# A change to a kernel

A Trainium2 kernel in raw Bass. Each change is traced through the code before it is run; then its result is given, and at the end why.

## The inputs

From the reference program:

~~~python
kernel_name = 'mk_metaformer_d4_conv_nhwc256_r4_af5ec4'
~~~

The reference program's inputs, by name, type and shape:

~~~text
x: float32 [8, 32, 32, 64]
L0_conv_in_proj_w: float32 [2, 296, 64]
L0_conv_conv_w: float32 [2, 160, 1, 4]
L0_conv_conv_b: float32 [2, 160]
L0_conv_dt_bias: float32 [2, 8]
L0_conv_A_log: float32 [2, 8]
L0_conv_D: float32 [2, 8]
L0_conv_norm_w: float32 [2, 128]
L0_conv_out_proj_w: float32 [2, 64, 128]
L0_ffn_Wr: float32 [64, 8]
L0_ffn_br: float32 [8]
L0_ffn_W1: float32 [8, 64, 64]
L0_ffn_b1: float32 [8, 64]
L0_ffn_g1: float32 [8, 64]
L0_ffn_be1: float32 [8, 64]
L0_ffn_m1: float32 [8, 64]
L0_ffn_v1: float32 [8, 64]
L0_ffn_W2: float32 [8, 64, 64]
L0_ffn_b2: float32 [8, 64]
L0_ffn_g2: float32 [8, 64]
L0_ffn_be2: float32 [8, 64]
L0_ffn_m2: float32 [8, 64]
L0_ffn_v2: float32 [8, 64]
L0_ffn_Wo: float32 [8, 64, 64]
L0_ffn_bo: float32 [8, 64]
L1_conv_accumulators: float32 [32, 32, 64, 64]
L1_ffn_gate_w: float32 [64, 8]
L1_ffn_gate_b: float32 [8]
L1_ffn_W1: float32 [8, 64, 128]
L1_ffn_b1: float32 [8, 128]
L1_ffn_W2: float32 [8, 128, 64]
L1_ffn_b2: float32 [8, 64]
L2_conv_accumulators: float32 [32, 32, 64, 64]
L2_ffn_U_i: float32 [64, 64]
L2_ffn_V_i: float32 [64, 64]
L2_ffn_b_i: float32 [64]
L2_ffn_U_f: float32 [64, 64]
L2_ffn_V_f: float32 [64, 64]
L2_ffn_b_f: float32 [64]
L2_ffn_U_c: float32 [64, 64]
L2_ffn_V_c: float32 [64, 64]
L2_ffn_b_c: float32 [64]
L2_ffn_U_o: float32 [64, 64]
L2_ffn_V_o: float32 [64, 64]
L2_ffn_b_o: float32 [64]
L3_conv_dw_kernel: float32 [7, 7, 64, 1]
L3_conv_bn_gamma: float32 [64]
L3_conv_bn_beta: float32 [64]
L3_conv_bn_mean: float32 [64]
L3_conv_bn_var: float32 [64]
L3_conv_wq: float32 [64, 64]
L3_conv_wk: float32 [64, 64]
L3_conv_wv: float32 [64, 64]
L3_conv_wo: float32 [64, 64]
L3_conv_attn_scale: float32 []
L3_ffn_router_w: float32 [8, 64]
L3_ffn_w1: float32 [8, 64, 64]
L3_ffn_b1: float32 [8, 64]
L3_ffn_w2: float32 [8, 64, 64]
L3_ffn_b2: float32 [8, 64]
~~~

## The kernel

This version passes the check below. Parts that the changes do not touch are left out, as marked.

~~~python
from contextlib import ExitStack
import numpy as np
import concourse.bass as bass
from concourse import mybir
P = 128
B, IMG, C = 8, 32, 64
NT = IMG
TT = IMG
J, B4 = 2, 4
NB, DI, DS, NH, HD = 2, 128, 16, 8, 16
ZD = DI + NH
XBC = DI + 2 * DS
PROJ = ZD + XBC
E = 8
KT = 7
PADI = IMG + KT - 1
LB = 8
NEG = -1.0
F32 = mybir.dt.float32
BF16 = mybir.dt.bfloat16
ALU = mybir.AluOpType
ACT = mybir.ActivationFunctionType
AX = mybir.AxisListType.X
PACK = [
    ("ident", 128, 128), ("triblk", 128, 128), ("strictblk", 128, 128), ("indblk", 128, 128),
    ("tri32", 128, 32), ("maskb", 128, 4),
]
for _b in range(NB):
    PACK += [(f"wzd{_b}", 64, ZD), (f"wxbc{_b}", 128, XBC), (f"taps{_b}", 128, 2 * XBC),
             (f"alog{_b}", 128, NH), (f"dskip{_b}", 128, NH), (f"normw{_b}", 128, 1), (f"wout{_b}", 128, 2 * C)]
BIASES = [(f"bias{_b}", 1, PROJ) for _b in range(NB)]
PACK += BIASES
FIRST = "wr"
PACK += [("wr", 64, E), ("f0w1", 64, E * 64), ("f0w2", 128, 512), ("f0wo", 128, 512)]
PACK += [(f"f0{_n}{_l}", 128, 4) for _l in (1, 2) for _n in ("b", "g", "be", "m", "v")]
PACK += [("m1gate", 64, E), ("m1w1", 64, E * 128), ("m1b1", 128, 8), ("m1w2", 128, 512)]
PACK += [("ugo", 65, 128), ("ui", 65, 64), ("vgo", 64, 128), ("vi", 64, 64)]
PACK += [("dw", 128, KT * KT), ("bng", 128, 1), ("bnb", 128, 1), ("bnm", 128, 1), ("bnv", 128, 1),
         ("wq", 64, 64), ("wk", 64, 64), ("wvT", 64, 64), ("wo3", 64, 64), ("ascale", 128, 1)]
PACK += [("m2gate", 64, E), ("m2w1", 64, E * 64), ("m2b1", 128, 4), ("m2w2", 128, 512)]
LATE_BIASES = [("br", 1, E), ("f0bo", 1, 512), ("m1gateb", 1, E), ("m1b2", 1, 512), ("m2gateb", 1, E), ("m2b2", 1, 512)]
PACK += LATE_BIASES
COL = {}
_at = 0
for _n, _r, _c in PACK:
    COL[_n] = (_r, _at, _c)
    _at += _c
NPACK = _at
NFIRST = COL[FIRST][1]
NBIAS0 = sum(_c for _, _, _c in BIASES)
NBIAS = NBIAS0 + sum(_c for _, _, _c in LATE_BIASES)
BCOL = {}
_at = 0
for _n, _r, _c in BIASES + LATE_BIASES:
    BCOL[_n] = _at
    _at += _c
DVE_A = 12
class Steps:
    def __init__(self, eng, sem, tile, per_tile):
        self.eng, self.sem, self.base, self.per, self.n = eng, sem, tile * per_tile, per_tile, 0
    def did(self, ins):
        ins.then_inc(self.sem, 1)
        self.n += 1
    def wait(self):
        self.eng.wait_ge(self.sem, self.base + self.n)
    def end(self):
        assert self.n == self.per, (self.sem, self.n, self.per)
def bc(ap, axis, n):
    ap = ap.unsqueeze(axis)
    shape = list(ap.shape)
    shape[axis] = n
    return ap.broadcast_to(shape)
def build(nc, x_in, pack_in, acc1_in, acc2_in, out):
    with ExitStack() as ctx:
        def resident(name, *shape):
            return ctx.enter_context(nc.sbuf_tensor(name, list(shape), F32))
        sems = {}
        phase = [""]
        def sem(name):
            if name not in sems:
                sems[name] = nc.alloc_semaphore(name=f"{phase[0]}{name}")
            return sems[name]
        def next_phase():
            nc.all_engine_barrier()
            nc.clear_and_free_semaphores(list(sems.values()))
            nc.all_engine_barrier()
            sems.clear()
            phase[0] += "n_"
        X = resident("X", P, NT, J, C)
        W = resident("W", P, NPACK)
        ident = W[:, COL["ident"][1]:COL["ident"][1] + 128]
        def w(name, c0=0, c1=None):
            r, at, c = COL[name]
            return W[0:r, at + c0:at + (c if c1 is None else c1)]
        def wb(name):
            r, at, c = COL[name]
            return bias3[:, BCOL[name]:BCOL[name] + c]
        bias3 = ctx.enter_context(nc.sbuf_tensor("bias3", [65, NBIAS], BF16))
        ones3 = ctx.enter_context(nc.sbuf_tensor("ones3", [65, P], BF16))
        wpair = resident("wpair", P, NB, 2, XBC)
        aneg = resident("aneg", P, NB, J, NH)
        dhalf = resident("dhalf", P, NB, J, NH)
        wout = resident("wout", P, NB, 2 * C)
        bn0s = resident("bn0s", P, 2, 4)
        bn0b = resident("bn0b", P, 2, 4)
        lwgo = resident("lwgo", 65, 128)
        lwi = resident("lwi", 65, 64)
        lvgo = resident("lvgo", 64, 128)
        lvi = resident("lvi", 64, 64)
        wr8 = resident("wr8", 64, E)
        bn3s = resident("bn3s", P, 1)
        bn3b = resident("bn3b", P, 1)
        wqs = resident("wqs", 64, 64)
        wvo = resident("wvo", 64, 64)
        epst = resident("epst", P, 4)
        tmp0 = resident("tmp0", P, 64)
        epss = resident("epss", P, J, 2)
        psA = ctx.enter_context(nc.psum_tensor("psA", [P, 2, 512], F32))
        psB = ctx.enter_context(nc.psum_tensor("psB", [P, 2, 512], F32))
        psC = ctx.enter_context(nc.psum_tensor("psC", [P, 2, 512], F32))
        psL = ctx.enter_context(nc.psum_tensor("psL", [P, 2, 512], F32))
        img = resident("img", P, B4, PADI, PADI)
        x6d = nc.dram_tensor("x6d", [B, IMG * IMG, C], F32)
        phase1 = ctx.enter_context(ExitStack())
        def sb(name, *shape):
            return phase1.enter_context(nc.sbuf_tensor(name, list(shape), F32))
        bpart = phase1.enter_context(nc.sbuf_tensor("bpart", [1, 3, NBIAS], BF16))
# ... lines 128 to 134 left out
        NSER = 7
# ... lines 136 to 151 left out
        def lnbuf(k):
            return dict(st=sb(f"{k}_st", P, J, 6), mv=sb(f"{k}_mv", P, J, 2), rs=sb(f"{k}_rs", P, J),
                        xn=sb(f"{k}_xn", P, J, C))
# ... lines 155 to 157 left out
        f_big = sb("f_big", P, J, E, C);
        c_ln = [lnbuf("c1"), lnbuf("c2")]
        c_mx = [sb(f"c_mx{k}", P, 2, J) for k in (0, 1)]
        c_e = [sb(f"c_e{k}", P, J, 2, C) for k in (0, 1)]
        c_eT = [sb(f"c_eT{k}", P, 2, B + 1, 16) for k in (0, 1)]
        c_r = [sb(f"c_r{k}", 64, J, 16) for k in (0, 1)]
        c_q = [sb(f"c_q{k}", 64, B, TT) for k in (0, 1)]
        c_l = [sb(f"c_l{k}", P, J, C) for k in (0, 1)]
        accb = [sb(f"accb{k}", P, 16, C) for k in (0, 1)]
        def moe_bufs(m, make, nch):
            return dict(ln={n: make(f"{m}_{n}", *sh) for n, sh in (("st", (P, J, 6)), ("mv", (P, J, 2)), ("rs", (P, J)), ("xn", (P, J, C)))},
                        xT=make(f"{m}_xT", 64, J * P), g=make(f"{m}_g", P, J, 14), mx=make(f"{m}_mx", P, J), sm=make(f"{m}_sm", P, J),
                        d=make(f"{m}_d", P, J, E), top=make(f"{m}_top", P, J, 8), rep=make(f"{m}_rep", P, J, 8),
                        rest=make(f"{m}_rest", P, J, 14), cw=make(f"{m}_cw", P, J, E), h=make(f"{m}_h", P, nch, 256),
                        big=make(f"{m}_big", P, J, E, C), red=make(f"{m}_red", P, J, C))
        mix1 = moe_bufs("m0", sb, 8)
        r_ln = lnbuf("r"); r_xT = sb("r_xT", 65, B, TT)
        r_wk = sb("r_wk", 64, 96); r_c3 = sb("r_c3", 64, 2, 24); r_tc = sb("r_tc", 64, LB)
        r_h = sb("r_h", 64, TT + 1, LB); r_hT = sb("r_hT", 64, B, TT)
        p_ln = lnbuf("p")
        pow_m = epst[:, 0:2]
        EPS = {1e-5: 0, 1e-6: 1}
        block_ctx = nc.Block()
        block = block_ctx.__enter__()
        def settle(eng):
            eng.sem_inc(sem("apart"), 1)
        def ln_vector(dve, k, buf, src, i1, s0, dup=False, out=None):
            yield s0
            settle(dve)
            for j in range(J):
                last = nc.vector.bn_stats(buf["st"][:, j, :], src[:, j, :])
            last.then_inc(sem(k + "_stats"), 1)
            dve.wait_ge(sem(k + "_stats"), i1)
            settle(dve)
            for j in range(J):
                last = nc.vector.bn_aggr(buf["mv"][:, j, :], buf["st"][:, j, :])
            last.then_inc(sem(k + "_var"), 1)
            yield s0 + 1
            dve.wait_ge(sem(k + "_rstd"), i1)
            for j in range(J):
                o = buf["xn"][:, j] if out is None else out[:, j]
                s = src[:, j, :]
                if dup:
# ... lines 201 to 203 left out
        def ln_pool(pool, k, buf, eps, i1):
            pool.wait_ge(sem(k + "_var"), i1)
            nc.gpsimd.tensor_tensor(buf["rs"][:, :], buf["mv"][:, :, 1], epss[:, :, EPS[eps]], ALU.add).then_inc(sem(k + "_vare"), 1)
            pool.wait_ge(sem(k + "_vare"), i1)
            nc.gpsimd.tensor_tensor(buf["rs"][:, :], buf["rs"][:, :], pow_m, ALU.pow).then_inc(sem(k + "_rstd"), 1)
        a_ln = dict(st=a_st, mv=a_mv, rs=a_rs)
        EXC, EXS, EXT = 0, 1, 2
        def mamba_pe(pe, i):
            for k in range(NB):
# ... lines 213 to 225 left out
                for j in range(J):
                    if j:
                        yield s0 + 3
                    hfl = hb[:, k].rearrange("p s b t -> p s (b t)")
                    nc.tensor.matmul(psA[:, j, 0:PROJ], ones3[:], wb(f"bias{k}"), start=True, stop=False)
                    nc.tensor.matmul(psA[:, j, 0:ZD], hfl[0:64, 0, j * P:(j + 1) * P], w(f"wzd{k}"), start=False, stop=False)
                    nc.tensor.matmul(psA[:, j, ZD:PROJ], hfl[:, 0, j * P:(j + 1) * P], wpair[:, k, 0, :], start=False, stop=False)
                    last = nc.tensor.matmul(psA[:, j, ZD:PROJ], hfl[:, 1, j * P:(j + 1) * P], wpair[:, k, 1, :], start=False, stop=True)
                last.then_inc(sem("a_zx"), 1)
                yield s0 + 6
# ... lines 236 to 291 left out
        def mamba_act(act, i):
            for k in range(NB):
# ... lines 294 to 302 left out
                nc.scalar.activation(a_u[:], a_abs[:], ACT.Exp).then_inc(sem("a_u"), 1)
                nc.scalar.activation(a_T[:], psA[:, :, 0:PROJ], ACT.Tanh, scale=0.5).then_inc(sem("a_T"), 1)
                yield s0 + 7
                act.wait_ge(sem("a_bct"), n)
# ... lines 307 to 329 left out
        def norm_dve(dve, i):
            yield 28
            if not (isinstance(i, int) and i == 0):
                dve.wait_ge(sem("a_feed"), i * 2)
            yield from ln_vector(dve, "a", a_ln, X[:, i], i + 1, 28, dup=True, out=a_xn)
        def mamba_dve(dve, i):
            for k in range(NB):
# ... lines 337 to 351 left out
                st.did(v.tensor_scalar(a_rx[:], raw, 0.0, None, ALU.max)); st.wait()
                v.scalar_tensor_tensor(a_abs[:], a_rx[:], -2.0, raw, ALU.mult, ALU.add).then_inc(sem("a_rx"), 1)
                dve.wait_ge(sem("a_hh"), n)
                v.tensor_copy(hb[64:128, k, 0, :, 0:1], hh[64:128, k, :, 2:3])
# ... lines 356 to 358 left out
                dve.wait_ge(sem("a_T"), n)
                v.scalar_tensor_tensor(a_S[:], a_T[:], 1.0, psA[:, :, 0:PROJ], ALU.add, ALU.mult).then_inc(sem("a_S"), 1)
                dve.wait_ge(sem("a_u"), n)
                s_, pq = a_t[:, 0], a_t[:, 1]
                st.did(v.tensor_scalar(pq, a_u[:], 2.0, None, ALU.add)); st.wait()
                st.did(v.reciprocal(a_t[:, 2], pq)); st.wait()
                st.did(v.tensor_tensor(s_, a_u[:], a_t[:, 2], ALU.mult)); st.wait()
# ... lines 366 to 368 left out
                flat = lambda t: t[:].rearrange("p a n -> p (a n)")
                st.did(v.tensor_tensor_scan(flat(a_h2), flat(a_h0), flat(a_h1), 0.0, ALU.mult, ALU.add)); st.wait()
                st.did(v.tensor_tensor(pq.rearrange("p j h -> p (j h)"), a_h2[:, :, NSER - 1], s1, ALU.mult)); st.wait()
                st.did(v.scalar_tensor_tensor(a_dt[:], pq, 2.0, a_rx[:], ALU.mult, ALU.add)); st.wait()
                st.did(v.tensor_tensor(a_a[:], a_dt[:], aneg[:, k], ALU.mult)); st.wait()
                v.tensor_tensor(a_dtm[:], bc(a_dt[:], 3, B4), bc(bc(w("maskb"), 1, NH), 1, J), ALU.mult)
# ... lines 375 to 396 left out
                dve.wait_ge(sem("a_sd"), n)
                v.tensor_tensor(state[:, k], a_sd[:], psA[0:64, 0, 0:256].rearrange("p (j d) -> p j d", j=J), ALU.add).then_inc(sem("a_yo"), 1)
                yield s0 + 12
                dve.wait_ge(sem("a_yo"), n)
                dve.wait_ge(sem("a_xd"), n)
                yf = a_y[:].rearrange("p j d -> p (j d)")
                st.did(v.tensor_tensor(yf, yf, a_xd[:].rearrange("p j d -> p (j d)"), ALU.add)); st.wait()
                yield s0 + 13
                dve.wait_ge(sem("a_yi"), n)
                st.did(v.tensor_tensor(yf, yf, a_yi[:].rearrange("p j d -> p (j d)"), ALU.add)); st.wait()
                v.tensor_tensor(a_y[:], a_y[:], a_S[:, :, 0:DI], ALU.mult).then_inc(sem("a_y"), 1)
                yield s0 + 15
# ... lines 409 to 417 left out
        def mamba_pool(pool, i):
            for k in range(NB):
# ... lines 420 to 442 left out
                settle(pool)
                g.tensor_scalar(a_r2[:], a_ss[:], 1.0 / DI, 4e-5, ALU.mult, ALU.add).then_inc(sem("a_r2e"), 1)
                pool.wait_ge(sem("a_r2e"), n)
                g.tensor_tensor(a_r2[:], a_r2[:], pow_m, ALU.pow).then_inc(sem("a_r2"), 1)
        def ffn0_pe(pe, i):
# ... lines 448 to 469 left out
            nc.tensor.matmul(psB[:, 0, 0:E], ones3[:], wb("br"), start=True, stop=False)
            nc.tensor.matmul(psB[:, 0, 0:E], f_fr[:].rearrange("p b t -> p (b t)"), wr8[:], start=False, stop=True).then_inc(sem("f_lg"), 1)
            yield 20
            pe.wait_ge(sem("f_w"), i1)
# ... lines 474 to 500 left out
        def ffn0_dve(dve, i):
# ... lines 502 to 507 left out
            st = Steps(dve, sem("f_steps"), i, 3)
            st.did(v.tensor_reduce(f_ft[:], f_xT[:].rearrange("p b t -> p t b"), AX, ALU.add)); st.wait()
            v.tensor_copy(f_fr[:], bc(f_ft[:], 1, B4)).then_inc(sem("f_feat"), 1)
            yield 17
# ... lines 512 to 522 left out
        def experts_pool(pool, i, k, big, s0, done):
            g = nc.gpsimd
            yield s0
            pool.wait_ge(sem(k + "_big"), i + 1)
            st = Steps(pool, sem(k + "_halves"), i, 3)
            for n in (4, 2, 1):
                st.did(g.tensor_tensor(big[:, :, 0:n], big[:, :, 0:n], big[:, :, n:2 * n], ALU.add)); st.wait()
            st.end()
            g.tensor_tensor(X[:, i], X[:, i], big[:, :, 0], ALU.add).then_inc(sem(done), 1)
        def prod_pe(pe, i, k, ps, s0):
            i1, c = i + 1, f"c{k}"
            yield s0 + 3
# ... lines 535 to 558 left out
            last.then_inc(sem(c + "_qT"), 1)
        def prod_act(act, i, k, ps, s0):
            i1, c = i + 1, f"c{k}"
            yield s0 + 2
# ... lines 563 to 573 left out
            act.wait_ge(sem(c + "_qT"), i1)
            nc.scalar.activation(c_l[k][:].rearrange("p j c -> p (j c)"), ps[:, 0, 0:P], ACT.Ln).then_inc(sem(c + "_l"), 1)
        def prod_dve(dve, i, k, ps, s0, before, done):
            i1, c = i + 1, f"c{k}"
            v = nc.vector
# ... lines 579 to 597 left out
        def x6_store(sp, i):
            yield 23
            sp.wait_ge(sem("x6_done"), i + 1)
            for j in range(J):
                sp.dma_start(x6d[j * B4:(j + 1) * B4, bass.ts(i, TT), :], X[:, i, j]).then_inc(sem("x6_out"), 16)
        def acc_load(sp, i, k, src):
            sp.dma_start(accb[k][:], src[i]).then_inc(sem(f"c{k}_acc"), 16)
        def acc_next(sp, i, k, src):
            yield 28
            if not (isinstance(i, int) and i == NT - 1):
                sp.wait_ge(sem(f"c{k}_mm"), i + 1)
                acc_load(sp, i + 1, k, src)
        def moe_pe(pe, i, m, u, ps, nch, names, before, s0=0):
            i1 = i + 1
            gate, gateb, w1, w2, b2 = names
# ... lines 613 to 647 left out
            last.then_inc(sem(m + "_y"), 1)
        def moe_act(act, i, m, u, ps, nch, b1, s0=0):
            i1 = i + 1
            yield 5
            act.wait_ge(sem(m + "_xT"), i1)
            nc.scalar.activation(u["xT"][:], ps[0:64, 0, 0:256], ACT.Copy).then_inc(sem(m + "_xTs"), 1)
            yield 7
            act.wait_ge(sem(m + "_ld"), i1)
            nc.scalar.activation(u["g"][:, :, 0:E], u["d"][:], ACT.Exp).then_inc(sem(m + "_p"), 1)
            for r in range(nch // 4):
                yield s0 + 10 + 3 * r
                act.wait_ge(sem(m + "_mm1"), i * (nch // 4) + (r + 1))
                for q in range(4):
                    e = r * 4 + q
                    last = nc.scalar.activation(u["h"][:, e], ps[:, q // 2, (q % 2) * 256:(q % 2 + 1) * 256], ACT.Gelu, bias=w(b1, e, e + 1))
                last.then_inc(sem(m + "_h"), 1)
        def moe_dve(dve, i, m, u, ps, x, before, done, renorm, s0=0):
            i1 = i + 1
            v = nc.vector
# ... lines 667 to 671 left out
            dve.wait_ge(sem(m + "_lg"), i1)
            st = Steps(dve, sem(m + "_steps"), i, 15 if renorm else 8)
            lg = ps[:, 1, 0:J * E].rearrange("p (j e) -> p j e", j=J)
            st.did(v.tensor_reduce(u["mx"][:], lg, AX, ALU.max)); st.wait()
            v.tensor_tensor(u["d"][:], lg, bc(u["mx"][:], 2, E), ALU.subtract).then_inc(sem(m + "_ld"), 1)
            yield s0 + 8
            dve.wait_ge(sem(m + "_p"), i1)
            p_ = u["g"][:, :, 0:E]
            st.did(v.tensor_reduce(u["sm"][:], p_, AX, ALU.add)); st.wait()
            st.did(v.reciprocal(u["sm"][:], u["sm"][:])); st.wait()
            st.did(v.tensor_tensor(p_, p_, bc(u["sm"][:], 2, E), ALU.mult)); st.wait()
# ... lines 683 to 692 left out
            if renorm:
                st.did(v.tensor_reduce(u["sm"][:], u["cw"][:], AX, ALU.add)); st.wait()
                st.did(v.tensor_scalar(u["sm"][:], u["sm"][:], 1e-12, None, ALU.max)); st.wait()
                st.did(v.reciprocal(u["mx"][:], u["sm"][:])); st.wait()
                st.did(v.tensor_tensor(u["cw"][:], u["cw"][:], bc(u["mx"][:], 2, E), ALU.mult)); st.wait()
            yield s0 + 19
            dve.wait_ge(sem(m + "_y"), i1)
            big = v.tensor_tensor(u["big"][:], ps[:].rearrange("p j (e c) -> p j e c", e=E), bc(u["cw"][:], 3, C), ALU.mult)
            if not renorm:
                big.then_inc(sem(m + "_big"), 1)
# ... lines 703 to 705 left out
            yield s0 + 20
            st.did(v.tensor_reduce(u["red"][:], u["big"][:].rearrange("p j e c -> p j c e"), AX, ALU.add)); st.wait()
            st.did(v.tensor_tensor(u["red"][:], u["red"][:], u["ln"]["xn"][:], ALU.add)); st.wait()
            st.end()
            v.tensor_tensor(x, x, u["red"][:], ALU.add).then_inc(sem(done), 1)
        def xproj_pe(pe, i, mixed):
            yield 21
            pe.wait_ge(sem("r_xn"), i + 1)
            pe.wait_ge(sem("x4_done"), mixed)
            settle(pe)
            for j in range(J):
                last = nc.tensor.transpose(psC[0:64, 1, j * P:(j + 1) * P], r_ln["xn"][:, j], ident)
            last.then_inc(sem("r_xT"), 1)
            yield 25
            pe.wait_ge(sem("r_xTs"), i + 1)
            settle(pe)
            yield 32
            pe.wait_ge(sem("r_hr"), i * TT + 1)
            ps = psL[:, 0, :].rearrange("p (t q b) -> p t q b", q=2, b=LB)
            xv = r_xT[:].rearrange("p b t -> p t b")
            nc.tensor.matmul(ps[:, :, 0], lwgo[:], xv, start=True, stop=False, skip_group_check=True)
            nc.tensor.matmul(ps[0:64, :, 1], lwi[:], xv, start=False, stop=False, skip_group_check=True).then_inc(sem("r_xp"), 1)
        def xproj_act(act, i):
            yield 22
            act.wait_ge(sem("r_xT"), i + 1)
            nc.scalar.activation(r_xT[0:64].rearrange("p b t -> p (b t)"), psC[0:64, 1, 0:256], ACT.Copy).then_inc(sem("r_xTs"), 1)
        def xproj_dve(dve, i):
            dve.wait_ge(sem("x5_done"), i + 2)
            yield from ln_vector(dve, "r", r_ln, X[:, i], i + 1, 18)
        TO = r_wk[:, 58:82:3]
        QT = TT // 4
        def lstm_pe(pe, i):
            pe.wait_ge(sem("r_xp"), i + 1)
            for t in range(TT):
                yield t - 0.5
                pe.wait_ge(sem("r_hr"), i * TT + (t + 1))
                h = r_h[:, t if t else TT]
                c = t * 2 * LB
                nc.tensor.matmul(psL[:, 0, c:c + LB], lvgo[:], h, start=False, stop=False, skip_group_check=True)
                nc.tensor.matmul(psL[0:64, 0, c + LB:c + 2 * LB], lvi[:], h, start=False, stop=False, skip_group_check=True)\
                    .then_inc(sem("r_z"), 1)
        def lstm_act(act, i):
            for t in range(TT):
                yield t - 0.5
                n = i * TT + (t + 1)
                c = t * 2 * LB
                act.wait_ge(sem("r_z"), n)
                o = r_wk[:, 2:2 + 84].rearrange("p (g x) -> p g x", x=28)[:, 0:2, 0:24:3]
                nc.scalar.activation(o, psL[0:64, 0, c:c + 2 * LB].rearrange("p (g b) -> p g b", b=LB), ACT.Tanh).then_inc(sem("r_gi"), 1)
                nc.scalar.activation(TO, psL[64:128, 0, c:c + LB], ACT.Tanh)
                yield t
                act.wait_ge(sem("r_c"), n)
                nc.scalar.activation(r_tc[:], r_c3[:, t % 2, 2::3], ACT.Tanh, scale=0.5).then_inc(sem("r_tc"), 1)
        def lstm_dve(dve, i):
            v = nc.vector
            for t in range(TT):
                yield t - 0.5
                n = i * TT + (t + 1)
                dve.wait_ge(sem("r_hc"), n)
                dve.wait_ge(sem("r_gi"), n)
                v.tensor_tensor_scan(r_c3[:, t % 2, :], r_wk[:, 0:24], r_wk[:, 30:54], 0.0, ALU.mult, ALU.add).then_inc(sem("r_c"), 1)
                yield t
                if t % QT == 0:
                    dve.wait_ge(sem("r_hT"), i * 4 + (t // QT + 1))
                dve.wait_ge(sem("r_tc"), n)
                v.scalar_tensor_tensor(r_h[:, t + 1], TO, 1.0, r_tc[:], ALU.add, ALU.mult).then_inc(sem("r_hr"), 1)
                dve.wait_ge(sem("r_hr"), n + 1)
                v.scalar_tensor_tensor(r_wk[:, 32:56:3], r_h[:, t + 1], 0.5, r_c3[:, t % 2, 2::3], ALU.mult, ALU.mult).then_inc(sem("r_hc"), 1)
        def lstm_pool(pool, i):
            for q in range(4):
                yield (22, 23, 26, 33)[q]
                pool.wait_ge(sem("r_hr"), i * TT + (QT * q + QT + 1))
                if q == 0:
                    pool.wait_ge(sem("p_hT"), i + 1)
                settle(pool)
                nc.gpsimd.tensor_copy(r_hT[:, :, QT * q:QT * q + QT].rearrange("p b t -> p t b"), r_h[:, QT * q + 1:QT * q + QT + 1])\
                    .then_inc(sem("r_hT"), 1)
        def post_pe(pe, i, mixed):
            yield 21
            pe.wait_ge(sem("r_hT"), i * 4 + 8)
            pe.wait_ge(sem("x4_done"), mixed)
            settle(pe)
            for j in range(J):
                last = nc.tensor.transpose(psC[:, 0, j * C:(j + 1) * C], r_hT[:, j * B4:(j + 1) * B4].rearrange("p b t -> p (b t)"),
                                           ident[0:64, 0:64])
            last.then_inc(sem("p_hT"), 1)
            yield 24
            pe.wait_ge(sem("p_xn"), i + 1)
            nc.tensor.transpose(psC[:, 1, 2 * P:3 * P], p_ln["xn"][:].rearrange("p j c -> p (j c)"), ident).then_inc(sem("p_xT"), 1)
            yield 25
            pe.wait_ge(sem("x6_free"), i + 1)
            settle(pe)
        def post_dve(dve, i):
            yield 22
            dve.wait_ge(sem("p_hT"), i + 2)
            for j in range(J):
                last = nc.vector.scalar_tensor_tensor(X[:, i, j], psC[:, 0, j * C:(j + 1) * C], 0.5, X[:, i, j], ALU.mult, ALU.add)
            last.then_inc(sem("x6_done"), 1)
            dve.wait_ge(sem("x6_done"), i + 1)
            yield from ln_vector(dve, "p", p_ln, X[:, i], i + 1, 22)
        def post_act(act, i):
            yield 24
            act.wait_ge(sem("p_xT"), i + 1)
            nc.scalar.activation(img[:, :, i + 3, 3:3 + IMG], psC[:, 1, 2 * P:3 * P].rearrange("p (b t) -> p b t", b=B4), ACT.Copy)\
                .then_inc(sem("x6_free"), 1)
        def at_slot(slot, step, *args):
            yield slot
            step(*args)
# ... lines 814 to 827 left out
        CREDITS = dict(x1_done=1, x3_done=1, x4_done=1, x5_done=1, r_hr=1, r_hc=1, r_hT=4, p_hT=1, a_halo=2)
        M1 = ("m1gate", "m1gateb", "m1w1", "m1w2", "m1b2")
        LAG = dict(post=-1, lstm=0, xproj=1, mix=2, ffn=3, mamba=4, norm=5)
        FIRST_FULL, LAST_FULL = 1, NT - 1 - LAG["norm"]
        def turns(eng, parts_of, late):
            def turn(i):
                has = (lambda k: 0 <= i + LAG[k] < NT) if isinstance(i, int) else (lambda k: True)
                weave([part(i + LAG[k] if LAG[k] else i) for k, part in parts_of(i) if has(k)])
            for i in range(-LAG["norm"], FIRST_FULL):
                if i == -LAG["ffn"]:
                    late()
                turn(i)
            with eng.Fori(FIRST_FULL, LAST_FULL + 1) as i:
                turn(i)
            for i in range(LAST_FULL + 1, NT + 1):
                turn(i)
        @block.sync
        def _(sp):
            sp.dma_start(W[:, 0:NFIRST], pack_in[:, 0:NFIRST]).then_inc(sem("w_in"), 16)
            sp.dma_start(X[:, 0:3], x_in[:, 0:3]).then_inc(sem("x_in"), 16)
            sp.dma_start(W[:, NFIRST:], pack_in[:, NFIRST:]).then_inc(sem("w_late"), 16)
            sp.dma_start(X[:, 3:], x_in[:, 3:]).then_inc(sem("x_late"), 16)
            acc_load(sp, 0, 0, acc1_in)
            acc_load(sp, 0, 1, acc2_in)
            turns(sp, lambda i: [
                ("post", lambda n: x6_store(sp, n)),
                ("mix", lambda n: acc_next(sp, n, 1, acc2_in)),
                ("ffn", lambda n: acc_next(sp, n, 0, acc1_in))], lambda: None)
            sp.wait_ge(sem("x6_out"), NT * 32)
        @block.gpsimd
        def _(pool):
            g = nc.gpsimd
            g.memset(img[:], 0.0).then_inc(sem("img_zeroed"), 1)
            def late():
                pool.wait_ge(sem("w_late"), 16)
                for l in (1, 2):
                    g.tensor_scalar(bn0s[:, l - 1], w(f"f0v{l}"), 1.0, 1e-3, ALU.mult, ALU.add)
                g.tensor_scalar(bn3s[:], w("bnv"), 1.0, 1e-5, ALU.mult, ALU.add).then_inc(sem("pool_bn"), 1)
                pool.wait_ge(sem("pool_bn"), 1)
                for l in (1, 2):
                    g.tensor_tensor(bn0s[:, l - 1], bn0s[:, l - 1], epst[:, 0:4], ALU.pow)
                g.tensor_tensor(bn3s[:], bn3s[:], epst[:, 0:1], ALU.pow).then_inc(sem("pool_bn"), 1)
                pool.wait_ge(sem("late"), 1)
            pool.wait_ge(sem("setup"), 1)
            def ln_at(slot, k, buf, eps, i):
                return at_slot(slot, ln_pool, pool, k, buf, eps, i + 1)
# ... lines 874 to 903 left out
        def _(dve):
# ... lines 905 to 920 left out
            v.memset(mix1["rep"][:], NEG)
            v.memset(r_c3[:], 0.0)
            v.memset(r_h[:], 0.0)
            v.memset(r_wk[:], 0.0).then_inc(sem("zeroed"), 1)
            dve.wait_ge(sem("zeroed"), 1)
            v.memset(r_wk[:, 1:24:3], 1.0)
            for k in (0, 1):
                for h in range(2):
                    v.memset(c_eT[k][64 * h:64 * h + 64, h, B], 1.0)
            v.memset(r_wk[:, 31:54:3], 1.0).then_inc(sem("zeroed"), 1)
            dve.wait_ge(sem("zeroed"), 2)
            dve.wait_ge(sem("img_zeroed"), 1)
# ... lines 933 to 935 left out
            def split_biases(names, c0, c1, base):
                bias = W[0:1, COL[names[0][0]][1]:COL[names[0][0]][1] + c1 - c0]
                part, rest = bpart[:, :, c0:c1], brest[:, c0:c1]
                st = Steps(dve, sem(f"bias_steps{base}"), 0, 5)
                for n in range(3):
                    st.did(v.tensor_copy(part[:, n], bias if n == 0 else rest)); st.wait()
                    v.tensor_copy(bias3[32 * n:32 * n + 1, c0:c1], part[:, n])
                    if n < 2:
                        st.did(v.tensor_tensor(rest, bias if n == 0 else rest, part[:, n], ALU.subtract)); st.wait()
                st.end()
            split_biases(BIASES, 0, NBIAS0, 0)
# ... lines 947 to 958 left out
            def late():
                dve.wait_ge(sem("w_late"), 16)
                dve.wait_ge(sem("x_late"), 16)
                dve.wait_ge(sem("pool_bn"), 2)
                split_biases(LATE_BIASES, NBIAS0, NBIAS, 1)
                v.tensor_scalar(wr8[:], w("wr"), 1.0 / B, None, ALU.mult)
                for l in (0, 1):
                    v.tensor_tensor(bn0s[:, l], bn0s[:, l], w(f"f0g{l + 1}"), ALU.mult)
                    v.tensor_tensor(bn0b[:, l], w(f"f0b{l + 1}"), w(f"f0m{l + 1}"), ALU.subtract)
                v.tensor_tensor(bn3s[:], bn3s[:], w("bng"), ALU.mult).then_inc(sem("dve_setup"), 1)
                dve.wait_ge(sem("dve_setup"), 2)
                v.tensor_tensor(bn0b[:].rearrange("p l q -> p (l q)"), bn0b[:].rearrange("p l q -> p (l q)"),
                                bn0s[:].rearrange("p l q -> p (l q)"), ALU.mult)
                v.tensor_tensor(bn3b[:], bn3s[:], w("bnm"), ALU.mult).then_inc(sem("dve_setup"), 1)
                dve.wait_ge(sem("dve_setup"), 3)
                for l in (0, 1):
                    v.tensor_tensor(bn0b[:, l], bn0b[:, l], w(f"f0be{l + 1}"), ALU.add)
                v.tensor_tensor(bn3b[:], w("bnb"), bn3b[:], ALU.subtract)
                v.tensor_copy(lwgo[:, 0:64], w("ugo", 0, 64))
                v.tensor_scalar(lwgo[:, 64:128], w("ugo", 64, 128), 0.5, None, ALU.mult)
                v.tensor_scalar(lwi[:], w("ui"), 0.5, None, ALU.mult)
                v.tensor_scalar(lvgo[:, 0:64], w("vgo", 0, 64), 0.5, None, ALU.mult)
                v.tensor_scalar(lvgo[:, 64:128], w("vgo", 64, 128), 0.25, None, ALU.mult)
                v.tensor_scalar(lvi[:], w("vi"), 0.25, None, ALU.mult)
                v.tensor_scalar(wqs[:], w("wq"), w("ascale")[0:64], None, ALU.mult).then_inc(sem("dve_setup"), 1)
                dve.wait_ge(sem("dve_setup"), 4)
                dve.sem_inc(sem("late"), 1)
            turns(dve, lambda i: [
                ("lstm", lambda n: lstm_dve(dve, n)),
                ("post", lambda n: post_dve(dve, n)),
                ("xproj", lambda n: xproj_dve(dve, n)),
                ("mix", lambda n: moe_dve(dve, n, "m0", mix1, psC, X[:, n], (sem("x3_done"), n + 2), "x4_done", False)),
                ("mix", lambda n: prod_dve(dve, n, 1, psC, 21, "x4_done", "x5_done")),
                ("ffn", lambda n: ffn0_dve(dve, n)),
                ("ffn", lambda n: prod_dve(dve, n, 0, psB, 25, "x2_done", "x3_done")),
                ("mamba", lambda n: mamba_dve(dve, n)),
                ("norm", lambda n: norm_dve(dve, n))], late)
        @block.tensor
        def _(pe):
            def mixed(i):
                last = i + LAG["mix"]
                return (min(last, NT - 1) if isinstance(i, int) else last) + 2
            pe.wait_ge(sem("setup"), 1)
            turns(pe, lambda i: [
# ... lines 1003 to 1013 left out
        NU = IMG * IMG // P
        XN = X[:].rearrange("p i j c -> p (i j) c")
        HALF = IMG * IMG // 2
        Y3 = resident("Y3", P, B4, IMG * IMG)
        conv = ExitStack()
        dg = conv.enter_context(nc.sbuf_tensor("dg", [P, KT * KT, P], F32))
        DVE_CHUNKS, POOL_CHUNKS, PE_CHUNKS = range(0, 4), range(4, 5), range(5, 8)
        def chunk(q):
            return Y3[:, q // 2, (q % 2) * HALF:(q % 2 + 1) * HALF]
        prod = conv.enter_context(nc.sbuf_tensor("prod", [P, 2, HALF], F32))
        def window(q, ky, kx):
            r0 = (q % 2) * 16
            return img[:, q // 2, r0 + ky:r0 + ky + 16, kx:kx + IMG] if isinstance(ky, int) else \
                img[:, q // 2, bass.ds(ky + r0, 16), kx:kx + IMG]
        with nc.Block() as block:
            @block.sync
            def _(sp):
                sp.dma_start(XN, x6d[:, :, :].rearrange("b (u p) c -> p (b u) c", p=P)).then_inc(sem("xn_in"), 16)
                sp.wait_ge(sem("xn_in"), 16)
            @block.vector
            def _(dve):
# ... lines 1035 to 1041 left out
                with dve.Fori(0, KT) as ky:
                    for kx in range(KT):
                        dve.wait_ge(sem("dve_tap"), ky * KT + (kx + 1))
                        for q in DVE_CHUNKS:
                            o = chunk(q).rearrange("p (r t) -> p r t", r=16)
                            last = v.scalar_tensor_tensor(o, window(q, ky, kx), w("dw")[:, bass.ds(ky * KT + kx, 1)], o, ALU.mult, ALU.add)
                        last.then_inc(sem("dve_tap"), 1)
            @block.gpsimd
            def _(pool):
                g = nc.gpsimd
                for q in POOL_CHUNKS:
                    o = chunk(q).rearrange("p (r t) -> p r t", r=16)
                    for t in range(KT * KT):
# ... lines 1055 to 1059 left out
                        if t:
                            pool.wait_ge(sem("pool_prod"), t + 1)
                            if t > 1:
                                pool.wait_ge(sem("pool_tap"), t - 1)
                            g.tensor_tensor(o, o, to, ALU.add).then_inc(sem("pool_tap"), 1)
            @block.scalar
            def _(act):
                def relu_norm(n, q, source):
                    nc.scalar.activation(chunk(q), source, ACT.Relu).then_inc(sem("relu"), 1)
                    act.wait_ge(sem("relu"), n + 1)
                    nc.scalar.activation(chunk(q), chunk(q), ACT.Identity, scale=bn3s[:], bias=bn3b[:]).then_inc(sem("y3"), 1)
# ... lines 1071 to 1082 left out
            def _(pe):
                nc.tensor.matmul(psB[0:64, 0, 0:64], w("wvT"), w("wo3"), start=True, stop=True).then_inc(sem("wvo"), 1)
                for n, q in enumerate(PE_CHUNKS):
                    if n >= 2:
                        pe.wait_ge(sem("relu"), n - 1)
                    for t in range(KT * KT):
                        if t % KT == 0 and n == 0:
                            pe.wait_ge(sem("diag"), t // KT + 1)
                        last = nc.tensor.matmul(psA[:, n % 2, :].rearrange("p (r t) -> p r t", r=16), dg[:, t], window(q, t // KT, t % KT),
                                                start=(t == 0), stop=(t == KT * KT - 1))
                    last.then_inc(sem("dw_mm"), 1)
        next_phase()
        conv.close()
        def sb2(name, *shape):
            return ctx.enter_context(nc.sbuf_tensor(name, list(shape), F32))
# ... lines 1098 to 1103 left out
        with nc.Block() as block:
            @block.sync
            def _(sp):
                for n in range(2):
                    sp.dma_start(ys[:, n], Y3[64 * n:64 * n + 64, 0, :]).then_inc(sem(f"ys{n}"), 16)
                with sp.Fori(1, B4) as b:
                    for n in range(2):
                        sp.wait_ge(sem("v_mm"), b * 2 + (n - 1))
                        sp.dma_start(ys[:, n], Y3[64 * n:64 * n + 64, b, :]).then_inc(sem(f"ys{n}"), 16)
            @block.tensor
            def _(pe):
                with pe.Fori(0, B4) as b:
                    for n in range(2):
# ... lines 1117 to 1132 left out
                        def scores(u):
                            pe.wait_ge(sem("a_exp"), g0 + (u + 1))
                            for h in range(2):
                                last = nc.tensor.matmul(pss[u % 2][:, h, :], qs[:, n, u * P:(u + 1) * P], ks[:, n, h * 512:(h + 1) * 512],
                                                        start=True, stop=True)
                            last.then_inc(sem("sc"), 1)
                        def turn_back(u):
                            pe.wait_ge(sem("oT"), g0 + (u + 1))
                            settle(pe)
                            nc.tensor.transpose(psL[:, u % 2, 2 * P:2 * P + C], oT[:, u % 2], ident[0:C, 0:C]).then_inc(sem("ob"), 1)
                        scores(0)
                        for u in range(NU):
# ... lines 1145 to 1188 left out
            def _(dve):
# ... lines 1190 to 1192 left out
                with dve.Fori(0, B4) as b:
                    for n in range(2):
# ... lines 1195 to 1198 left out
                        for u in range(NU + 1):
# ... lines 1200 to 1204 left out
                            if u:
# ... lines 1206 to 1210 left out
                                dve.wait_ge(sem("av"), g0 + (u + 2))
                                v.tensor_copy(oT[:, r], psL[0:C, r, 0:P]).then_inc(sem("oT"), 1)
                                dve.wait_ge(sem("rinv"), g0 + u)
                                dve.wait_ge(sem("ob"), g0 + u)
                                xo = XN[:, bass.ds(n * B4 * NU + b * NU + (u - 1), 1), :].rearrange("p o c -> p (o c)")
                                v.scalar_tensor_tensor(xo, psL[:, r, 2 * P:2 * P + C], rinv[:, r:r + 1], xo, ALU.mult, ALU.add).then_inc(sem("xo"), 1)
        next_phase()
        LANES = 4
        SKEW = 5
# ... lines 1220 to 1223 left out
        XT = X[:]
        with nc.Block() as block:
            @block.sync
            def _(sp):
                with sp.Fori(0, NT // LANES) as i:
                    for k in range(LANES):
                        sp.wait_ge(sem(f"done{k}"), i + 2)
                        sp.dma_start(o_v[:, bass.ds(i * (2 * LANES) + 2 * k, 2), :], XN[:, bass.ds(i * (2 * LANES) + 2 * k, 2), :])\
                            .then_inc(sem("out"), 16)
                sp.wait_ge(sem("out"), NT * 16)
            @block.gpsimd
            def _(pool):
                with pool.Fori(0, NT // LANES) as i:
                    for k in range(LANES):
                        ln_pool(pool, f"m{k}", mixes[k]["ln"], 1e-5, i + 1)
            @block.scalar
            def _(act):
                with act.Fori(0, NT // LANES) as i:
                    weave([moe_act(act, i, f"m{k}", mixes[k], banks[k], 4, "m2b1", SKEW * k) for k in range(LANES)])
            @block.vector
            def _(dve):
                for k in range(LANES):
                    nc.vector.memset(mixes[k]["g"][:], NEG)
                    last = nc.vector.memset(mixes[k]["rep"][:], NEG)
                last.then_inc(sem("pad"), 1)
                dve.wait_ge(sem("pad"), 1)
                for k in range(LANES):
                    dve.sem_inc(sem(f"done{k}"), 1)
                with dve.Fori(0, NT // LANES) as i:
                    weave([moe_dve(dve, i, f"m{k}", mixes[k], banks[k], XT[:, bass.ds(i * LANES + k, 1)].rearrange("p o j c -> p (o j) c"),
                                          None, f"done{k}", True, SKEW * k) for k in range(LANES)])
            @block.tensor
            def _(pe):
                with pe.Fori(0, NT // LANES) as i:
                    weave([moe_pe(pe, i, f"m{k}", mixes[k], banks[k], 4, M2, (sem(f"done{k}"), i + 1), SKEW * k) for k in range(LANES)])
def kernel(**inputs):
    import concourse.bacc as bacc
    from concourse.bass_utils import run_bass_kernel_spmd
    a = {k: np.asarray(v) for k, v in inputs.items()}
    pack = np.zeros((P, NPACK), np.float32)
    def put(name, v):
        r, at, c = COL[name]
        pack[0:r, at:at + c] = np.asarray(v).reshape(r, c)
    def rows(v, n=P):
        return np.tile(np.asarray(v).reshape(1, -1), (n, 1))
    def pairs(v):
        o = np.zeros((P, 4, 2, v.shape[2]), np.float32)
        for e in range(E):
            o[64 * (e % 2):64 * (e % 2) + 64, e // 2, e % 2] = v[e]
        return o
    def pairv(v):
        return v.reshape(4, 2 * 64).T
    p = np.arange(P)
    same = (p[:, None] // TT) == (p[None, :] // TT)
    put("ident", np.eye(P))
    put("triblk", same & (p[:, None] <= p[None, :]))
    put("strictblk", same & (p[:, None] > p[None, :]))
    put("indblk", (p[:, None] // TT) == (p[None, :] // DS) % B4)
    put("tri32", (p[:, None] % TT) <= np.arange(TT)[None, :])
    put("maskb", 0.5 * ((p[:, None] // TT) == np.arange(B4)[None, :]))
    for k in range(NB):
        wi, cw = a["L0_conv_in_proj_w"][k], a["L0_conv_conv_w"][k][:, 0]
        put(f"wzd{k}", np.concatenate([wi[0:DI], wi[DI + XBC:]]).T)
        put(f"wxbc{k}", np.concatenate([wi[DI:DI + XBC].T] * 2))
        taps = np.concatenate([rows(cw[:, 3], 64), rows(cw[:, 2], 64)]), np.concatenate([rows(cw[:, 1], 64), rows(cw[:, 0], 64)])
        put(f"taps{k}", np.concatenate(taps, 1))
        put(f"bias{k}", np.concatenate([np.zeros(DI, np.float32), a["L0_conv_dt_bias"][k], a["L0_conv_conv_b"][k]]))
        put(f"alog{k}", rows(a["L0_conv_A_log"][k]))
        put(f"dskip{k}", rows(a["L0_conv_D"][k]))
        put(f"normw{k}", a["L0_conv_norm_w"][k])
        put(f"wout{k}", np.concatenate([a["L0_conv_out_proj_w"][k].T] * 2, 1))
    put("wr", a["L0_ffn_Wr"]); put("br", a["L0_ffn_br"])
    put("f0w1", a["L0_ffn_W1"].transpose(1, 0, 2)); put("f0w2", pairs(a["L0_ffn_W2"])); put("f0wo", pairs(a["L0_ffn_Wo"]))
    put("f0bo", a["L0_ffn_bo"])
    for l in (1, 2):
        for n, k in (("b", "b"), ("g", "g"), ("be", "be"), ("m", "m"), ("v", "v")):
            put(f"f0{n}{l}", pairv(a[f"L0_ffn_{k}{l}"]))
    put("m1gate", a["L1_ffn_gate_w"]); put("m1gateb", a["L1_ffn_gate_b"]); put("m1w1", a["L1_ffn_W1"].transpose(1, 0, 2))
    put("m1b1", a["L1_ffn_b1"].T); put("m1w2", a["L1_ffn_W2"].transpose(1, 0, 2)); put("m1b2", a["L1_ffn_b2"])
    u, v, bb = ({g: a[f"L2_ffn_{n}_{g}"] for g in "cio"} for n in "UVb")
    put("ugo", np.concatenate([np.concatenate([u["c"], bb["c"][None]]), np.concatenate([u["o"], bb["o"][None]])], 1))
    put("ui", np.concatenate([u["i"], bb["i"][None]]))
    put("vgo", np.concatenate([v["c"], v["o"]], 1)); put("vi", v["i"])
    put("dw", np.tile(a["L3_conv_dw_kernel"].reshape(KT * KT, C).T, (2, 1)))
    for n, k in (("bng", "gamma"), ("bnb", "beta"), ("bnm", "mean"), ("bnv", "var")):
        put(n, np.tile(a[f"L3_conv_bn_{k}"], 2))
    put("wq", a["L3_conv_wq"]); put("wk", a["L3_conv_wk"]); put("wvT", a["L3_conv_wv"].T); put("wo3", a["L3_conv_wo"])
    put("ascale", np.full(P, a["L3_conv_attn_scale"]))
    put("m2gate", a["L3_ffn_router_w"].T); put("m2gateb", np.zeros(E)); put("m2w1", a["L3_ffn_w1"].transpose(1, 0, 2))
    put("m2b1", pairv(a["L3_ffn_b1"])); put("m2w2", pairs(a["L3_ffn_w2"])); put("m2b2", a["L3_ffn_b2"])
    x = a["x"].reshape(J, B4, NT, TT, C).transpose(1, 3, 2, 0, 4).reshape(P, NT, J, C)
    accs = [a[f"L{l}_conv_accumulators"].reshape(NT, 2, 16, C, C).transpose(0, 1, 3, 2, 4).reshape(NT, P, 16, C) for l in (1, 2)]
    arrays = {"x_in": x, "pack_in": pack, "acc1_in": accs[0], "acc2_in": accs[1]}
    arrays = {k: np.ascontiguousarray(v) for k, v in arrays.items()}
    nc = bacc.Bacc("TRN2", target_bir_lowering=False, num_devices=1)
    args = [nc.dram_tensor(k, v.shape, F32, kind="ExternalInput").ap() for k, v in arrays.items()]
    o = nc.dram_tensor("out_x", (B, IMG * IMG, C), F32, kind="ExternalOutput").ap()
    build(nc, *args, o)
    r = run_bass_kernel_spmd(nc, [arrays], core_ids=[0]).results[0]["out_x"]
    return np.asarray(r).reshape(B, IMG, IMG, C)
~~~

## The check

Each version is built for the chip and then run in the instruction-level simulator with its race detector on. The run must end, and the outputs must be finite and agree with the reference within bounds. A version can fail by a data race, a semaphore race, a deadlock, NaN or inf, wrong values, a read of memory that it has not written, or a refusal by the build. The simulator fills memory that was never written with NaN and refuses most reads of bytes that still belong to an earlier tile. The race detector takes semaphore waits and drains, with what follows from them, as order. Queue order serves between TensorE's matmuls and transposes, except in the row-tile case below; on another engine it does not order a compute instruction's write after an earlier compute instruction's read, whatever the distance. It also counts as data races, when nothing orders them, two engines on one PSUM bank and 32-partition quadrant, reads included; two matmuls from different row tiles of one tiling mode into one bank and quadrant; and two Pool instructions in which different Q7 cores both read or both write the same 16 partitions, the cores being counted from each operand's start partition. A wait on an engine's compute instruction covers its earlier compute instructions. Most reads of SBUF or PSUM bytes last written under another tensor's name are refused, padding included.

## Change 1, to the kernel above

~~~diff
--- before.py
+++ after.py
@@ -34,7 +34,8 @@
 PACK += [("wr", 64, E), ("f0w1", 64, E * 64), ("f0w2", 128, 512), ("f0wo", 128, 512)]
 PACK += [(f"f0{_n}{_l}", 128, 4) for _l in (1, 2) for _n in ("b", "g", "be", "m", "v")]
 PACK += [("m1gate", 64, E), ("m1w1", 64, E * 128), ("m1b1", 128, 8), ("m1w2", 128, 512)]
-PACK += [("ugo", 65, 128), ("ui", 65, 64), ("vgo", 64, 128), ("vi", 64, 64)]
+RM = 96
+PACK += [("ua", 65, RM), ("ub", 65, RM), ("vab", 128, RM)]
 PACK += [("dw", 128, KT * KT), ("bng", 128, 1), ("bnb", 128, 1), ("bnm", 128, 1), ("bnv", 128, 1),
          ("wq", 64, 64), ("wk", 64, 64), ("wvT", 64, 64), ("wo3", 64, 64), ("ascale", 128, 1)]
 PACK += [("m2gate", 64, E), ("m2w1", 64, E * 64), ("m2b1", 128, 4), ("m2w2", 128, 512)]
@@ -103,10 +104,9 @@
         wout = resident("wout", P, NB, 2 * C)
         bn0s = resident("bn0s", P, 2, 4)
         bn0b = resident("bn0b", P, 2, 4)
-        lwgo = resident("lwgo", 65, 128)
-        lwi = resident("lwi", 65, 64)
-        lvgo = resident("lvgo", 64, 128)
-        lvi = resident("lvi", 64, 64)
+        lua = resident("lua", 65, RM)
+        lub = resident("lub", 65, RM)
+        lvab = resident("lvab", P, RM)
         wr8 = resident("wr8", 64, E)
         bn3s = resident("bn3s", P, 1)
         bn3b = resident("bn3b", P, 1)
@@ -173,7 +173,8 @@
         mix1 = moe_bufs("m0", sb, 8)
         r_ln = lnbuf("r"); r_xT = sb("r_xT", 65, B, TT)
         r_wk = sb("r_wk", 64, 96); r_c3 = sb("r_c3", 64, 2, 24); r_tc = sb("r_tc", 64, LB)
-        r_h = sb("r_h", 64, TT + 1, LB); r_hT = sb("r_hT", 64, B, TT)
+        r_h = sb("r_h", P, TT + 1, 2, LB)
+        r_hT = sb("r_hT", 64, B, TT)
         p_ln = lnbuf("p")
         pow_m = epst[:, 0:2]
         EPS = {1e-5: 0, 1e-6: 1}
@@ -723,8 +724,8 @@
             pe.wait_ge(sem("r_hr"), i * TT + 1)
             ps = psL[:, 0, :].rearrange("p (t q b) -> p t q b", q=2, b=LB)
             xv = r_xT[:].rearrange("p b t -> p t b")
-            nc.tensor.matmul(ps[:, :, 0], lwgo[:], xv, start=True, stop=False, skip_group_check=True)
-            nc.tensor.matmul(ps[0:64, :, 1], lwi[:], xv, start=False, stop=False, skip_group_check=True).then_inc(sem("r_xp"), 1)
+            nc.tensor.matmul(ps[0:RM, :, 0], lua[:], xv, start=True, stop=False, skip_group_check=True)
+            nc.tensor.matmul(ps[0:RM, :, 1], lub[:], xv, start=False, stop=False, skip_group_check=True).then_inc(sem("r_xp"), 1)
         def xproj_act(act, i):
             yield 22
             act.wait_ge(sem("r_xT"), i + 1)
@@ -739,11 +740,9 @@
             for t in range(TT):
                 yield t - 0.5
                 pe.wait_ge(sem("r_hr"), i * TT + (t + 1))
-                h = r_h[:, t if t else TT]
+                h = r_h[:, t if t else TT].rearrange("p s b -> p (s b)")
                 c = t * 2 * LB
-                nc.tensor.matmul(psL[:, 0, c:c + LB], lvgo[:], h, start=False, stop=False, skip_group_check=True)
-                nc.tensor.matmul(psL[0:64, 0, c + LB:c + 2 * LB], lvi[:], h, start=False, stop=False, skip_group_check=True)\
-                    .then_inc(sem("r_z"), 1)
+                nc.tensor.matmul(psL[0:RM, 0, c:c + 2 * LB], lvab[:], h, start=False, stop=False, skip_group_check=True).then_inc(sem("r_z"), 1)
         def lstm_act(act, i):
             for t in range(TT):
                 yield t - 0.5
@@ -752,7 +751,8 @@
                 act.wait_ge(sem("r_z"), n)
                 o = r_wk[:, 2:2 + 84].rearrange("p (g x) -> p g x", x=28)[:, 0:2, 0:24:3]
                 nc.scalar.activation(o, psL[0:64, 0, c:c + 2 * LB].rearrange("p (g b) -> p g b", b=LB), ACT.Tanh).then_inc(sem("r_gi"), 1)
-                nc.scalar.activation(TO, psL[64:128, 0, c:c + LB], ACT.Tanh)
+                for s in range(2):
+                    nc.scalar.activation(TO[32 * s:32 * s + 32], psL[64:RM, 0, c + s * LB:c + (s + 1) * LB], ACT.Tanh)
                 yield t
                 act.wait_ge(sem("r_c"), n)
                 nc.scalar.activation(r_tc[:], r_c3[:, t % 2, 2::3], ACT.Tanh, scale=0.5).then_inc(sem("r_tc"), 1)
@@ -768,9 +768,11 @@
                 if t % QT == 0:
                     dve.wait_ge(sem("r_hT"), i * 4 + (t // QT + 1))
                 dve.wait_ge(sem("r_tc"), n)
-                v.scalar_tensor_tensor(r_h[:, t + 1], TO, 1.0, r_tc[:], ALU.add, ALU.mult).then_inc(sem("r_hr"), 1)
+                for s in range(2):
+                    last = v.scalar_tensor_tensor(r_h[64 * s:64 * s + 64, t + 1, s], TO, 1.0, r_tc[:], ALU.add, ALU.mult)
+                last.then_inc(sem("r_hr"), 1)
                 dve.wait_ge(sem("r_hr"), n + 1)
-                v.scalar_tensor_tensor(r_wk[:, 32:56:3], r_h[:, t + 1], 0.5, r_c3[:, t % 2, 2::3], ALU.mult, ALU.mult).then_inc(sem("r_hc"), 1)
+                v.scalar_tensor_tensor(r_wk[:, 32:56:3], r_h[0:64, t + 1, 0], 0.5, r_c3[:, t % 2, 2::3], ALU.mult, ALU.mult).then_inc(sem("r_hc"), 1)
         def lstm_pool(pool, i):
             for q in range(4):
                 yield (22, 23, 26, 33)[q]
@@ -778,7 +780,7 @@
                 if q == 0:
                     pool.wait_ge(sem("p_hT"), i + 1)
                 settle(pool)
-                nc.gpsimd.tensor_copy(r_hT[:, :, QT * q:QT * q + QT].rearrange("p b t -> p t b"), r_h[:, QT * q + 1:QT * q + QT + 1])\
+                nc.gpsimd.tensor_copy(r_hT[:, :, QT * q:QT * q + QT].rearrange("p b t -> p t b"), r_h[0:64, QT * q + 1:QT * q + QT + 1, 0])\
                     .then_inc(sem("r_hT"), 1)
         def post_pe(pe, i, mixed):
             yield 21
@@ -974,12 +976,12 @@
                 for l in (0, 1):
                     v.tensor_tensor(bn0b[:, l], bn0b[:, l], w(f"f0be{l + 1}"), ALU.add)
                 v.tensor_tensor(bn3b[:], w("bnb"), bn3b[:], ALU.subtract)
-                v.tensor_copy(lwgo[:, 0:64], w("ugo", 0, 64))
-                v.tensor_scalar(lwgo[:, 64:128], w("ugo", 64, 128), 0.5, None, ALU.mult)
-                v.tensor_scalar(lwi[:], w("ui"), 0.5, None, ALU.mult)
-                v.tensor_scalar(lvgo[:, 0:64], w("vgo", 0, 64), 0.5, None, ALU.mult)
-                v.tensor_scalar(lvgo[:, 64:128], w("vgo", 64, 128), 0.25, None, ALU.mult)
-                v.tensor_scalar(lvi[:], w("vi"), 0.25, None, ALU.mult)
+                v.tensor_copy(lua[:, 0:64], w("ua", 0, 64))
+                v.tensor_scalar(lua[:, 64:RM], w("ua", 64, RM), 0.5, None, ALU.mult)
+                v.tensor_scalar(lub[:], w("ub"), 0.5, None, ALU.mult)
+                v.tensor_scalar(lvab[0:64, 64:RM], w("vab", 64, RM)[0:64], 0.25, None, ALU.mult)
+                v.tensor_scalar(lvab[64:P], w("vab")[64:P], 0.25, None, ALU.mult)
+                v.tensor_scalar(lvab[0:64, 0:64], w("vab", 0, 64)[0:64], 0.5, None, ALU.mult)
                 v.tensor_scalar(wqs[:], w("wq"), w("ascale")[0:64], None, ALU.mult).then_inc(sem("dve_setup"), 1)
                 dve.wait_ge(sem("dve_setup"), 4)
                 dve.sem_inc(sem("late"), 1)
@@ -1301,9 +1303,9 @@
     put("m1gate", a["L1_ffn_gate_w"]); put("m1gateb", a["L1_ffn_gate_b"]); put("m1w1", a["L1_ffn_W1"].transpose(1, 0, 2))
     put("m1b1", a["L1_ffn_b1"].T); put("m1w2", a["L1_ffn_W2"].transpose(1, 0, 2)); put("m1b2", a["L1_ffn_b2"])
     u, v, bb = ({g: a[f"L2_ffn_{n}_{g}"] for g in "cio"} for n in "UVb")
-    put("ugo", np.concatenate([np.concatenate([u["c"], bb["c"][None]]), np.concatenate([u["o"], bb["o"][None]])], 1))
-    put("ui", np.concatenate([u["i"], bb["i"][None]]))
-    put("vgo", np.concatenate([v["c"], v["o"]], 1)); put("vi", v["i"])
+    ub = {g: np.concatenate([u[g], bb[g][None]]) for g in "cio"}
+    put("ua", np.concatenate([ub["c"], ub["o"][:, :32]], 1)); put("ub", np.concatenate([ub["i"], ub["o"][:, 32:]], 1))
+    put("vab", np.concatenate([np.concatenate([v["c"], v["o"][:, :32]], 1), np.concatenate([v["i"], v["o"][:, 32:]], 1)]))
     put("dw", np.tile(a["L3_conv_dw_kernel"].reshape(KT * KT, C).T, (2, 1)))
     for n, k in (("bng", "gamma"), ("bnb", "beta"), ("bnm", "mean"), ("bnv", "var")):
         put(n, np.tile(a[f"L3_conv_bn_{k}"], 2))
~~~

### Trace

Step 1. The hunks in order.
- PACK: `ugo`, `ui`, `vgo`, `vi` (128+64+128+64 = 384 columns) become `ua`, `ub`, `vab` (3 x 96 = 288), with `RM = 96`.
- Residents: `lwgo`, `lwi`, `lvgo`, `lvi` become `lua`, `lub` [65,96] and `lvab` [128,96].
- `r_h` grows from [64,33,8] to [128,33,2,8].
- `xproj_pe`: both matmuls write `ps[0:RM]` of `psL` bank 0.
- `lstm_pe`: two matmuls become one, K=128, M=96, N=16, with `r_z`.
- `lstm_act`: the `TO` activation becomes two, on 32 partitions each.
- `lstm_dve`: the `r_h` write becomes two, with `r_hr` on the second; the `r_hc` instruction reads `r_h[0:64, t + 1, 0]`.
- `lstm_pool` reads `r_h[0:64, ..., 0]`.
- `late()` on the Vector engine fills the new weights.
- Host: `ua`, `ub` and `vab` are packed.

Step 2. Host shapes. `ub["c"]` is [65,64] and `ub["o"][:, :32]` is [65,32], so `ua` is [65,96]; `ub` is likewise i plus o's last 32. `vab` stacks [64,96] on [64,96], giving [128,96]. Each matches its PACK entry in `reshape(r, c)`. The local dict `ub` does not replace `u`, `v` or `bb`, which were read before it.

Step 3. Are all bytes of the new weights written, with the old scales? `lua[:, 0:64]` is a copy (c: 1), `lua[:, 64:RM]` takes 0.5 (o), and `lub[:]` takes 0.5 (i and o). Recurrent: `lvab[0:64, 0:64]` takes 0.5 (c), `lvab[0:64, 64:RM]` 0.25 (o), `lvab[64:P]` 0.25 (i and o). The old factors were c 1/0.5, o 0.5/0.25, i 0.5/0.25. All 128x96 cells are covered. Inputs and outputs of each instruction start on the same partition, 0 or 64. They precede the `wqs` instruction that increments `dve_setup`; the wait for 4 covers them before `sem_inc(sem("late"), 1)`. The PE's wait on `late` is in left-out lines, which the diff does not touch.

Step 4. Does the K=128 product give the two gate sets separately? For t=5 the moving operand is `r_h[:, 5]` as [128,16]. Column b (s=0) has h on partitions 0-63 and should have zero on 64-127; column 8+b has the reverse. Then columns 0-7 get V_c and V_o[:, :32], and columns 8-15 get V_i and V_o[:, 32:]. The zeros come from `v.memset(r_h[:], 0.0)`, which covers all 128 partitions. Later writes are only `r_h[64 * s:64 * s + 64, t + 1, s]`, so the off-diagonal halves stay zero. The memset is followed by the incrementing `r_wk` memset and `wait_ge(sem("zeroed"), 1)`, so it is complete before any step. At t=0, i=0 the PE reads slot 32, zero throughout: the correct initial state. At t=0, i=1 it reads slot 32 as written at t=31 of i=0, both diagonal halves.

Step 5. PSUM accumulation. `ps[0:RM, :, 0]` is [96,32,8], matching `xv`'s 32x8 columns. With `start=True` it clears the bits of bank 0 on quadrants 0-2, as the Trainium skill's PSUM page says for ceil(96/32)x32 partitions. It writes columns 16t..16t+7. The second matmul, `start=False`, writes 16t+8..16t+15 over clear bits and so overwrites. M is 96 in both, so every quadrant written later has its bits set on all 512 columns. The step matmul at c=16t (0, 80, 496) covers 16 columns up to 512, inside the bank, and adds to both projections. Formerly only partitions 0-63 held the second set; now rows 64-95 hold it too and are projected by `lub`. Quadrant 3 is neither written nor read by the LSTM. Output start 0 is a legal column position, and K=65 and K=128 both start at row 0.

Step 6. Activations. The first reads `psL[0:64]` columns c..c+15 as two groups of 8: c and i, as before. `TO[0:32]` takes rows 64-95 at c..c+7, which is o[0:32]; `TO[32:64]` takes rows 64-95 at c+8..c+15, which is o[32:64]. Input and output are each [32,8], at starts 64 to 0 or 32. Scalar reads of PSUM and writes to SBUF are legal. The `TO` writes carry no increment; does the Vector read wait for them? `r_tc` is incremented by a later Scalar instruction, and `wait_ge(sem("r_tc"), n)` covers both.

Step 7. Could the next `TO` write overtake a Vector read? Both `r_h` instructions read `TO`, and only the second increments `r_hr`; a wait on it covers the first. The chain is `r_hr` to the PE's wait for i*32+t+1, then `r_z`, then the Scalar wait. For i=0, t=1 the PE waits for 2: one credit plus the t=0 increment. There is still one increment per step, so values such as 33 at the turn's end agree. The credit's own increment is in left-out lines.

Step 8. Bank conflict: the next step's matmul could meet the Scalar reads of rows 64-95. It waits `r_hr`, after `r_tc`, after all three gate activations. The next projection waits `r_hr` at i*TT+1, the value after every step of the previous tile, so it also follows the last reads.

Step 9. The new lower-half write of slot t+1 against readers. Only the PE reads partitions 64-127. Its reading of slot t+1 in the previous tile was followed by `r_z`, `r_gi` and the Vector wait on `r_gi`. For slot 32, the t=0 matmul reads it and the t=31 write follows by the same chain. The upper half's Pool reader is guarded by the unchanged `r_hT` wait every 8 steps; Pool's source [64,8,8] matches its destination.

Step 10. Vector operands. `TO` and `r_tc` both start at partition 0, so the different-quadrant hang does not arise; the output may start at 64. The two writes are disjoint. The read of `r_h[0:64, t + 1, 0]` follows `wait_ge(sem("r_hr"), n + 1)`, thus both writes. Its overwriting a tile later follows the `r_hc` wait.

Step 11. Space: W and the resident weights each shrink by 96x4 = 384 bytes, and `r_h` grows by 264x4 = 1056, so net growth is 288 bytes per partition. The total cannot be formed from the printed lines.

Step 12. Weighing. No fault was found. The riskiest new access is the split `TO` and `r_h` handoff, closed by the `r_tc` wait and by `r_hr` on the second write; the zero halves are closed by the whole-buffer memset. What remains is the unseen space total and the left-out lines. The forecast is that the version passes.

Verdict before the run: it passes the check (chance of passing: 92 in 100).

### Result

The version passed the check.

## Why change 1 passed

A near version failed with a data race:

~~~text
RaceCondition: Single-core race (core 0)
WRITE(lvab) without proper synchronization with prior op WRITE(lvab) which is DVE instruction #151, but this WRITE is only synchronized with DVE instructions through #144.
Prior Instruction I-3185 : DVE TensorScalarPtr out=[dt.float32@lvab_set:[[96, 128], [1, 96]]] in=[dt.float32@W_set+5990:[[8992, 128], [1, 96]], 0.25] op0=AluOpType.mult reverse0=False op1=AluOpType.bypass reverse1=False apply_transpose=False is_tensor_scalar_addr=False is_scalar_tensor_tensor=False is_tensor_tensor_scan=False negate_second_output=False 
[cut]
~~~

From that version to this one:

~~~diff
--- before.py
+++ after.py
@@ -980,5 +980,6 @@
                 v.tensor_scalar(lua[:, 64:RM], w("ua", 64, RM), 0.5, None, ALU.mult)
                 v.tensor_scalar(lub[:], w("ub"), 0.5, None, ALU.mult)
-                v.tensor_scalar(lvab[:], w("vab"), 0.25, None, ALU.mult)
+                v.tensor_scalar(lvab[0:64, 64:RM], w("vab", 64, RM)[0:64], 0.25, None, ALU.mult)
+                v.tensor_scalar(lvab[64:P], w("vab")[64:P], 0.25, None, ALU.mult)
                 v.tensor_scalar(lvab[0:64, 0:64], w("vab", 0, 64)[0:64], 0.5, None, ALU.mult)
                 v.tensor_scalar(wqs[:], w("wq"), w("ascale")[0:64], None, ALU.mult).then_inc(sem("dve_setup"), 1)
~~~

The place that could most easily have broken is the filling of `lvab`, which needs two scales: 0.5 for the c gate and 0.25 for the rest. The near version scaled all of `lvab[:]` by 0.25 and then rewrote `lvab[0:64, 0:64]` with 0.5, with no wait between the two Vector instructions.

Its message names a DVE write of `lvab` over 128 partitions and 96 columns with factor 0.25 as the prior instruction, #151. The later write was synchronized only through #144. The message as cut does not print the later write, but the near version has only one other writer of `lvab`, the 0.5 one.

The rule comes from the message: a second Vector write to the same bytes needs synchronization with the first, and queue order does not supply it.

This version writes three disjoint rectangles: `lvab[0:64, 64:RM]` (64 x 32), `lvab[64:P]` (64 x 96) and `lvab[0:64, 0:64]` (64 x 64). These are 2048 + 6144 + 4096 = 12288 cells, exactly 128 x 96, so no byte is written twice and none is missed. The `wqs` increment of `dve_setup` and the wait for 4 then cover all three before `late`.

The Trainium skill's VectorE page measures stale same-engine reads after writes; on a chip the near version is not run.

The trace in hindsight. The forecast was right. Step 3 came nearest to the deciding place: it lists the three `lvab` regions and says "All 128x96 cells are covered". It tests coverage and scale but not overlap, and overlap is what separates this version from the near one. Step 12 then names the `TO` and `r_h` handoff as the riskiest access and leaves out the order of the `lvab` writes.

The recounts agree: 384 columns become 288, and the net growth is 1056 - 768 = 288 bytes per partition.

The pass settles, for the build and the simulator, the space total left open in step 11, and the PE's wait on `late` and the `r_hr` credit increment, which steps 3 and 7 left to unprinted lines.

To carry over. When separate weight tensors are merged into one that needs different scales by region, check that the same-engine setup writes are disjoint as well as complete, or that a wait stands between overlapping ones.
